# A change to a kernel

A Trainium2 kernel in Tile. Each change is traced through the code before it is run; then its result is given, and at the end why.

## The inputs

From the reference program:

~~~python
kernel_name = 'mk_gnn_resnorm_d1_gnn_128_8f17db'
def setup_inputs(seed: int = 0):
    np.random.seed(seed)
    _w = jnp.asarray
    def _rec_inputs():
        import jax
        import jax.numpy as jnp
        _gk = jax.random.key(seed)
        x = -0.0008691 + 1 * jax.random.normal(jax.random.fold_in(_gk, 1), (50000, 128), jnp.float32)
        _s = jax.random.randint(jax.random.fold_in(_gk, 2), (800000,), 0, 50000, jnp.int32)
        _d = jax.random.randint(jax.random.fold_in(_gk, 3), (800000,), 0, 50000, jnp.int32)
        _loop = jnp.arange(50000, dtype=jnp.int32)
        src = jnp.concatenate([_s, _d, _loop])
        dst = jnp.concatenate([_d, _s, _loop])
        _o = jnp.argsort(dst, stable=True)
        src = src[_o]
        dst = dst[_o]
        edge_type_2 = jax.random.randint(jax.random.fold_in(_gk, 12), (1650000,), 0, 2, jnp.int32)
        return x, src, dst, edge_type_2
    x, src, dst, edge_type_2 = _rec_inputs()
    def _L0_gnn_setup():
        import jax, jax.numpy as jnp
        import numpy as np
        IN_DIM = 128
        OUT_DIM = 128
        N_NODES = 10000
        N_EDGES = 640000
        key = jax.random.key(seed)
        ks = jax.random.split(key, 9)
        X = jax.random.normal(ks[0], (N_NODES, IN_DIM), dtype=jnp.float32)
        edge_index = jax.random.randint(ks[1], (2, N_EDGES), 0, N_NODES, dtype=jnp.int64)
        edge_types = jax.random.randint(ks[2], (N_EDGES,), 0, 2, dtype=jnp.int64)
        s = 1.0 / np.sqrt(IN_DIM)
        W_data = jax.random.uniform(ks[3], (OUT_DIM, IN_DIM), minval=-s, maxval=s, dtype=jnp.float32)
        b_data = jax.random.uniform(ks[4], (OUT_DIM,), minval=-s, maxval=s, dtype=jnp.float32)
        W_control = jax.random.uniform(ks[5], (OUT_DIM, IN_DIM), minval=-s, maxval=s, dtype=jnp.float32)
        b_control = jax.random.uniform(ks[6], (OUT_DIM,), minval=-s, maxval=s, dtype=jnp.float32)
        W_self = jax.random.uniform(ks[7], (OUT_DIM, IN_DIM), minval=-s, maxval=s, dtype=jnp.float32)
        b_self = jax.random.uniform(ks[8], (OUT_DIM,), minval=-s, maxval=s, dtype=jnp.float32)
        return {'X': X, 'edge_index': edge_index, 'edge_types': edge_types, 'W_data': W_data, 'b_data': b_data, 'W_control': W_control, 'b_control': b_control, 'W_self': W_self, 'b_self': b_self}
    _L0_gnn_all = _L0_gnn_setup()
    _L0_gnn_in = {k: v for k, v in _L0_gnn_all.items() if k in ('W_data', 'b_data', 'W_control', 'b_control', 'W_self', 'b_self', )}
    del _L0_gnn_all
    return {
        "x": x,
        "src": src,
        "dst": dst,
        "edge_type_2": edge_type_2,
        "L0_gnn_W_data": _L0_gnn_in["W_data"],
        "L0_gnn_b_data": _L0_gnn_in["b_data"],
        "L0_gnn_W_control": _L0_gnn_in["W_control"],
        "L0_gnn_b_control": _L0_gnn_in["b_control"],
        "L0_gnn_W_self": _L0_gnn_in["W_self"],
        "L0_gnn_b_self": _L0_gnn_in["b_self"],
    }
~~~

## The kernel

This version passes the check below.

~~~python
import numpy as np
from contextlib import ExitStack
from itertools import zip_longest
import concourse.bacc as bacc
import concourse.bass as bass
import concourse.tile as tile
from concourse import mybir
from concourse._compat import with_exitstack
from concourse.bass_utils import run_bass_kernel_spmd
from concourse.masks import make_identity
F32 = mybir.dt.float32
BF16 = mybir.dt.bfloat16
U8 = mybir.dt.uint8
I32 = mybir.dt.int32
AF = mybir.ActivationFunctionType
ALU = mybir.AluOpType
AX = mybir.AxisListType
SP = mybir.EngineType.SP
DVE = mybir.EngineType.DVE
ACT = mybir.EngineType.Activation
N = 50000
D = 128
ROW = 4 * D
E = 1650000
P = 128
EPS = 1e-5
CH = 128
DST_PAD = 65536
R = 12
W = 60
Q = 2
PASS = 6
B = 112
C = R * Q
F = 43
TURNS = (34, 35)
S = sum(TURNS)
LOADS = 3
BEGIN = (0, -(-Q * TURNS[0] // 4) * 4)
X = BEGIN[1] + -(-Q * TURNS[1] // 4) * 4
R1 = R + 1
C1 = Q * R1
SIZES = [P] * R
SIZE = sum(SIZES)
CE = Q * SIZE
BE = CE + Q * (F + S)
NBLK = 2 + (E - CE) // BE
REST = E - CE - (NBLK - 2) * BE
REST_ROWS = [min(n, max(0, REST - q * SIZE - sum(SIZES[:r]))) for q in range(Q) for r, n in enumerate(SIZES)]
RCH = sum(n > 0 for n in REST_ROWS)
assert len(SIZES) == R and sum(REST_ROWS) == REST
GB = 10
GROUPS = -(-NBLK // GB)
GC = GB * C1
AHEAD = 2
SLOTS = 10
RAHEAD = 5
LOOP = 2048.0
COLS = 256
U = 35
CPP = -(-(-(-E // CH) + U) // P)
NCH = CPP * P
EPAD = NCH * CH
BIG = 16384.0
NB = 125
BLOCKS = N // NB
G = 8
BGROUPS = BLOCKS // G
QB = -(-BLOCKS // P)
assert NB * BLOCKS == N and G * BGROUPS == BLOCKS and (QB * P) % G == 0 and NCH < BIG
TBL = GROUPS * GB
GS = GB * Q
SPAN = 4
WIDE = SPAN * B
WG = -(-NBLK // SPAN)
CLAMPED = "it was clamped to this"
def plain(b):
    return b == 0 or b >= NBLK - 1
def row_bcast(ap, n=P):
    return bass.AP(tensor=ap.tensor, offset=ap.offset, ap=[[0, n], *ap.ap])
def straight(ctx, tc, c, x, x_t, edges_t, edges_f, src_x, dst_first, first_p, out):
    nc = tc.nc
    keep = ctx.enter_context(tc.tile_pool(name="keep", bufs=1))
    keep_ps = ctx.enter_context(tc.tile_pool(name="keep_ps", bufs=1, space=bass.MemoryType.PSUM))
    dram = ctx.enter_context(tc.tile_pool(name="vdram", bufs=2, space=bass.MemoryType.DRAM))
    eds = ctx.enter_context(tc.tile_pool(name="eds", bufs=2))
    ohp = ctx.enter_context(tc.tile_pool(name="ohp", bufs=AHEAD + 1))
    gat = ctx.enter_context(tc.tile_pool(name="gat", bufs=SLOTS))
    fil = ctx.enter_context(tc.tile_pool(name="fil", bufs=2))
    stp = ctx.enter_context(tc.tile_pool(name="stp", bufs=3))
    ps = ctx.enter_context(tc.tile_pool(name="ps", bufs=4, space=bass.MemoryType.PSUM))
    ps_r = ctx.enter_context(tc.tile_pool(name="ps_r", bufs=1, space=bass.MemoryType.PSUM))
    ps_l = ctx.enter_context(tc.tile_pool(name="ps_l", bufs=1, space=bass.MemoryType.PSUM))
    ps_o = ctx.enter_context(tc.tile_pool(name="ps_o", bufs=1, space=bass.MemoryType.PSUM))
    ctx.enter_context(tc.manual_schedule())
    idx0 = keep.tile([P, C1], I32, name="idx0")
    nc.sync.dma_start(idx0, edges_t[:, :C1])
    num = keep.tile([P, 2 * W], F32, name="num")
    nc.gpsimd.iota(num, pattern=[[1, 2 * W]], base=0, channel_multiplier=0,
                   allow_small_or_imprecise_dtypes=True)
    FILL = Q * F + C1
    small = keep_ps.tile([P, 2 * W + F + 2 * FILL + 2], F32, name="small")
    num_ps, rank_no_ps = small[:, :2 * W], small[:, 2 * W:2 * W + F]
    lists = [small[:, 2 * W + F + i * FILL:][:, :FILL] for i in range(2)]
    sums_at = [small[:Q * F, 2 * W + F + 2 * FILL + i:][:, :1] for i in range(2)]
    ones_b = keep.tile([P, P], BF16, name="ones_b")
    nc.vector.memset(ones_b, 1.0)
    below = keep.tile([P, P], BF16, name="below")
    nc.gpsimd.affine_select(out=below, in_=ones_b, pattern=[[1, P]], compare_op=ALU.is_gt, fill=0.0,
                            base=0, channel_multiplier=-1)
    nc.vector.tensor_copy(num_ps, num)
    rank_no = keep.tile([P, F], F32, name="rank_no")
    nc.vector.tensor_scalar(rank_no, num[:, :F], -LOOP, None, op0=ALU.add)
    nc.vector.tensor_copy(rank_no_ps, rank_no)
    node_no = keep.tile([Q * F, 2 * P], F32, name="node_no")
    nc.gpsimd.iota(node_no, pattern=[[1, 2 * P]], base=0, channel_multiplier=0,
                   allow_small_or_imprecise_dtypes=True)
    to_row = keep.tile([P, 2, P], BF16, name="to_row")
    nc.vector.memset(to_row, 0.0)
    for t in range(2):
        nc.vector.memset(to_row[:, t, t:t + 1], 1.0)
    bias = keep.tile([3, D], F32, name="bias")
    for i, b in enumerate((c["b_data"], c["b_ctrl"], c["b_self"])):
        nc.scalar.dma_start(bias[i:i + 1, :], row_bcast(b, 1))
    loads = {}
    col_g, rk_g, stay_g, v_g, cb_g, vp_g, vd_g = {}, {}, {}, {}, {}, {}, {}
    stats = keep.tile([P, 2, 2, GROUPS], F32, name="stats")
    nc.vector.memset(stats, 0.0)
    loops = keep.tile([P, GROUPS], F32, name="loops")
    one_g = {}
    def load_edges(g):
        t = eds.tile([1, GB * X], I32, name="one_g")
        nc.sync.dma_start(t, src_x[None, g * GB * X:(g + 1) * GB * X])
        one_g[g] = t
        t = eds.tile([P, 3, GB, C1], I32, name="sdt", bufs=1)
        nc.sync.dma_start(t.rearrange("p m b c -> p (m b c)"), edges_t[:, g * 3 * GC:(g + 1) * 3 * GC])
        f = eds.tile([GS, 3, F], I32, name="sdt_f", bufs=1)
        nc.sync.dma_start(f.rearrange("s m f -> s (m f)"), edges_f[g * GS:(g + 1) * GS, :])
        loads[g] = {n: t[:, m] for m, n in enumerate("sdt")} | {n + "f": f[:, m] for m, n in enumerate("sdt")}
    load_edges(0)
    BL = TBL
    first_i = keep.tile([P, BL, Q], I32, name="first_i")
    nc.sync.dma_start(first_i.rearrange("p b q -> p (b q)"), row_bcast(dst_first))
    base = keep.tile([P, BL, 1], F32, name="base")
    nc.vector.tensor_scalar(base, first_i[:, :, 0:1], 0.0, float(N - B), op0=ALU.max, op1=ALU.min)
    nc.vector.memset(base[:, 0:1, :], 0.0)
    nc.vector.memset(base[:, NBLK - 1:, :], float(N - B))
    begin = keep.tile([P, BL, Q], F32, name="begin")
    nc.vector.tensor_tensor(begin, first_i, base.to_broadcast([P, BL, Q]), op=ALU.subtract)
    nc.vector.tensor_scalar(begin, begin, 0.0, float(B - W), op0=ALU.max, op1=ALU.min)
    two_p = keep.tile([GS, 2, GROUPS], I32, name="two_p")
    nc.sync.dma_start(two_p, first_p.rearrange("s (m g) -> s m g", m=2))
    base_p = keep.tile([GS, GROUPS], F32, name="base_p")
    nc.vector.tensor_scalar(base_p, two_p[:, 1, :], 0.0, float(N - B), op0=ALU.max, op1=ALU.min)
    begin_p = keep.tile([GS, GROUPS], F32, name="begin_p")
    nc.vector.tensor_tensor(begin_p, two_p[:, 0, :], base_p, op=ALU.subtract)
    nc.vector.tensor_scalar(begin_p, begin_p, 0.0, float(B - W), op0=ALU.max, op1=ALU.min)
    nc.vector.tensor_tensor(begin_p, begin_p, base_p, op=ALU.add)
    wide = keep.tile([1, WG, SPAN], F32, name="wide")
    bases_f = keep.tile([1, WG * SPAN], F32, name="bases_f")
    nc.vector.memset(bases_f, float(N - B))
    nc.vector.tensor_copy(bases_f[:, :NBLK], base[0:1, :NBLK, 0])
    first_of_span = bases_f.rearrange("o (w s) -> o w s", s=SPAN)
    nc.vector.tensor_scalar(wide, first_of_span[:, :, 0:1].to_broadcast([1, WG, SPAN]), float(N - WIDE), None, op0=ALU.min)
    within = keep.tile([1, WG, SPAN], F32, name="within")
    nc.vector.tensor_tensor(within, first_of_span, wide, op=ALU.subtract)
    at_i = keep.tile([1, WG * SPAN, 4], I32, name="at_i")
    nc.vector.tensor_copy(at_i[:, :NBLK, :Q], begin[0:1, :NBLK, :])
    nc.vector.tensor_scalar(at_i[:, :, 3], within.rearrange("o w s -> o (w s)"), 0.0, float(WIDE - B), op0=ALU.max, op1=ALU.min)
    nc.vector.tensor_tensor(begin, begin, base.to_broadcast([P, BL, Q]), op=ALU.add)
    base_i = keep.tile([1, WG, 2 * SPAN], I32, name="base_i")
    nc.vector.tensor_scalar(base_i[:, :, 0], wide[:, :, 0], 4.0, None, op0=ALU.mult)
    nc.vector.tensor_scalar(base_i[:, :, 1:1 + SPAN], first_of_span, float(ROW), None, op0=ALU.mult)
    shift = keep.tile([1, NBLK], F32, name="shift")
    nc.vector.memset(shift, 0.0)
    nc.vector.tensor_tensor(shift[:, 1:], base[0:1, 1:NBLK, 0], base[0:1, :NBLK - 1, 0], op=ALU.subtract)
    nc.vector.tensor_scalar(at_i[:, :NBLK, 2], shift, 0.0, float(B), op0=ALU.max, op1=ALU.min)
    RING = 3
    sums = [keep.tile([P, 3, 2 * B], F32, name=f"sums{i}") for i in range(RING)]
    def clear_sums():
        for t in sums:
            nc.vector.memset(t, 0.0)
            nc.vector.memset(t[0:3, 2, :], 1.0)
            nc.vector.memset(t[0:2, 2, :], 0.0)
    def columns_of(d, t, first, name):
        rel = eds.tile(list(d.shape), F32, name="rel" + name, bufs=1)
        for r, a, f in first(rel, d):
            nc.vector.tensor_tensor(r, a, f, op=ALU.subtract)
        col = eds.tile(list(d.shape), F32, name="col" + name, bufs=1 if name else 2)
        nc.vector.tensor_scalar(col, t, 0.0, float(W), op0=ALU.not_equal, op1=ALU.mult)
        nc.vector.tensor_tensor(col, col, rel, op=ALU.add)
        return col, rel
    def check(d, rel, at, name):
        chk = eds.tile(list(d.shape), F32, name="chk" + name, bufs=1)
        nc.vector.scalar_tensor_tensor(chk, d, float(DST_PAD), rel, op0=ALU.is_lt, op1=ALU.mult)
        axes = AX.XY if len(d.shape) == 3 else AX.X
        nc.vector.tensor_reduce(at[0], chk, axes, ALU.min)
        nc.vector.tensor_reduce(at[1], chk, axes, ALU.max)
    def packed(src, col, name):
        lim = eds.tile(list(col.shape), F32, name="lim" + name, bufs=1)
        nc.vector.tensor_scalar(lim, col, 0.0, float(COLS - 1), op0=ALU.max, op1=ALU.min)
        v = eds.tile(list(col.shape), F32, name="v" + name)
        nc.vector.scalar_tensor_tensor(v, src, float(COLS), lim, op0=ALU.mult, op1=ALU.add)
        return v
    def columns(g):
        a = loads.pop(g)
        first = begin[:, g * GB:(g + 1) * GB, :]
        steps = "p b (q r) -> p b q r"
        def first_of(rel, d):
            yield (rel.rearrange(steps, r=R1), d.rearrange(steps, r=R1),
                   first[:, :, :, None].to_broadcast([P, GB, Q, R1]))
        def first_of_f(rel, d):
            yield rel, d, begin_p[:, g:g + 1].to_broadcast([GS, F])
        h = eds.tile([P, GB, Q, R1], BF16, name="h_loop", bufs=1)
        nc.vector.memset(h, 0.0)
        nc.vector.tensor_tensor(h[:, :, :, :R], a["s"].rearrange(steps, r=R1)[:, :, :, :R],
                                a["d"].rearrange(steps, r=R1)[:, :, :, :R], op=ALU.is_equal)
        rank = ps_r.tile([P, GB * Q, R1], F32, name="rank")
        hs_ = h.rearrange("p b q r -> p (b q) r")
        nc.tensor.matmul(rank, below, hs_, start=True, stop=False)
        for r in range(R):
            nc.tensor.matmul(rank[:, :, r + 1:], ones_b, hs_[:, :, r:r + 1].to_broadcast([P, GB * Q, R - r]),
                             start=False, stop=r == R - 1)
        col, rel = columns_of(a["d"], a["t"], first_of, "")
        check(a["d"], rel, [stats[:, 0, m, g:g + 1] for m in range(2)], "")
        col_f, rel_f = columns_of(a["df"], a["tf"], first_of_f, "_f")
        check(a["df"], rel_f, [stats[:GS, 1, m, g:g + 1] for m in range(2)], "_f")
        v = packed(a["s"], col, "")
        v_f = packed(a["sf"], col_f, "_f")
        cb = eds.tile([P, GB, C1], F32, name="cb")
        nc.vector.tensor_scalar(cb, a["t"], 0.0, float(P), op0=ALU.not_equal, op1=ALU.mult)
        nc.vector.tensor_tensor(cb, cb, a["d"], op=ALU.add)
        nc.vector.tensor_tensor(cb, cb, base[:, g * GB:(g + 1) * GB, :].to_broadcast([P, GB, C1]), op=ALU.subtract)
        rk = eds.tile([P, GB, C1], F32, name="rk")
        nc.vector.scalar_tensor_tensor(rk.rearrange("p b c -> p (b c)"), h.rearrange("p b q r -> p (b q r)"), -LOOP,
                                       rank.rearrange("p s r -> p (s r)"), op0=ALU.mult, op1=ALU.add)
        at = Q if g == 0 else 0
        n = (min((g + 1) * GB, NBLK - 1) - g * GB) * Q
        if n > at:
            nc.vector.tensor_reduce(loops[:, g:g + 1], rank[:, at:n, R:], AX.XY, ALU.min)
        else:
            nc.vector.memset(loops[:, g:g + 1], float(F))
        stay = eds.tile([P, GB, C1], F32, name="stay")
        nc.vector.scalar_tensor_tensor(stay, rk, F - LOOP, v, op0=ALU.is_ge, op1=ALU.mult)
        col_g[g], rk_g[g], stay_g[g], cb_g[g], vp_g[g] = col, rk, stay, cb, v_f
        if g == GROUPS - 1:
            idxs[NBLK - 1] = a["s"][:, NBLK - 1 - g * GB, :]
    def spread_out(g):
        vd_g[g] = dram.tile([GS * F], F32, name="vd")
        nc.sync.dma_start(vd_g[g].rearrange("(s f) -> s f", f=F), vp_g.pop(g))
    def spread_in(g):
        v = eds.tile([P, GB, Q, F], F32, name="vf_all")
        nc.sync.dma_start(v.rearrange("p b q f -> p (b q f)"), row_bcast(vd_g.pop(g)))
        v_g[g] = v
    def fill(b):
        if plain(b):
            return
        g, i = divmod(b, GB)
        two = lists[b % 2]
        vf, cb = two[:, :Q * F], two[:, Q * F:]
        nc.vector.tensor_copy(vf, v_g[g][:, i].rearrange("p q f -> p (q f)"))
        nc.vector.tensor_copy(cb, cb_g[g][:, i, :])
        m = fil.tile([P, C1, F], F32, name="m", bufs=1)
        nc.vector.tensor_tensor(m, rk_g[g][:, i, :, None].to_broadcast([P, C1, F]),
                                rank_no_ps[:, None, :].to_broadcast([P, C1, F]), op=ALU.is_equal)
        new = fil.tile([P, C1, F], F32, name="new", bufs=1)
        nc.vector.tensor_tensor(new.rearrange("p (q r) f -> p q r f", r=R1), m.rearrange("p (q r) f -> p q r f", r=R1),
                                vf.rearrange("p (q f) -> p q f", f=F)[:, :, None, :].to_broadcast([P, Q, R1, F]),
                                op=ALU.mult)
        v = fil.tile([P, C1], F32, name="v_new")
        nc.vector.tensor_reduce(v, new, AX.X, ALU.add)
        vi = fil.tile([P, C1], I32, name="vi")
        nc.vector.tensor_tensor(vi, v, stay_g[g][:, i, :], op=ALU.add)
        idx = fil.tile([P, C1], I32, name="idx", bufs=RAHEAD + 2)
        nc.vector.tensor_single_scalar(idx, vi, COLS.bit_length() - 1, op=ALU.logical_shift_right)
        nc.vector.scalar_tensor_tensor(col_g[g][:, i, :], idx, -float(COLS), vi, op0=ALU.mult, op1=ALU.add)
        idxs[b] = idx
        old = fil.tile([P, C1, F], F32, name="old", bufs=1)
        nc.vector.tensor_tensor(old, m, cb[:, :, None].to_broadcast([P, C1, F]), op=ALU.mult)
        by = fil.tile([P, Q, F], BF16, name="by")
        with nc.allow_low_precision(reason="whole numbers below 256, one of them not 0"):
            nc.vector.tensor_reduce(by, old.rearrange("p (q r) f -> p q f r", r=R1), AX.X, ALU.add)
        bys[b] = by
    def left_out_columns(b):
        if not plain(b):
            pc = sums_at[b % 2]
            nc.tensor.matmul(pc, bys.pop(b).rearrange("p q f -> p (q f)"), ones_b[:, 0:1], start=True, stop=True)
            pcs[b] = pc
    def left_out_matrix(b):
        if not plain(b):
            z = fil.tile([Q * F, 2, P], BF16, name="z", bufs=RAHEAD + 1)
            at = fil.tile([Q * F, 1], F32, name="at")
            nc.vector.tensor_copy(at, pcs.pop(b))
            nc.vector.tensor_scalar(z.rearrange("p t n -> p (t n)"), node_no, at, None, op0=ALU.is_equal)
            zs[b] = z
    def left_out_numbers(b):
        if not plain(b):
            z = zs.pop(b)
            pl = ps_l.tile([P, 3, P], F32, name="pl")
            nc.tensor.matmul(pl[:, :2, :].rearrange("p t n -> p (t n)"), ones_b[:Q * F, :],
                             z.rearrange("p t n -> p (t n)"), start=True, stop=True)
            for t in range(2):
                nc.tensor.matmul(pl[:, 2, :], to_row[:Q * F, t, :], z[:, t, :], start=t == 0, stop=t == 1)
            pls[b] = pl
    def left_out_rows(b):
        if not plain(b):
            rows = pls[b][:, :2, :B]
            nc.vector.tensor_tensor(rows, rows, xTs[b][:, None, :].to_broadcast([P, 2, B]), op=ALU.mult)
    def chunks_of(b, q):
        n = RCH if b == NBLK - 1 else C if b < NBLK else 0
        return range(q * R, max(q * R, min((q + 1) * R, n)))
    def column(k):
        return k // R * R1 + k % R
    def steps_of(b):
        return [q for q in range(Q) if len(chunks_of(b, q))]
    def passes_of(b):
        for p in range(C // PASS):
            q = p * PASS // R
            yield q, [k for k in chunks_of(b, q) if k // PASS == p]
    idxs = {0: idx0}
    bys, pcs, zs, pls, bases, ats, ys = {}, {}, {}, {}, {}, {}, {}
    ohs, cnts, accs, xTs, pos, hs, mvs, sds, os_ = {}, {}, {}, {}, {}, {}, {}, {}, {}
    x_t_bytes = x_t.bitcast(U8)
    out_bytes = out.rearrange("n d -> (n d)").bitcast(U8)
    wides, places = {}, {}
    def window(b):
        if b % SPAN:
            return
        n = min(SPAN, NBLK - b)
        w = b // SPAN
        _, regs = nc.values_load_multi_w_load_instructions(
            base_i[0:1, w, :1 + n], engines=[SP], min_val=0, max_val=(N - B) * ROW,
            skip_runtime_bounds_check_because=CLAMPED)
        for i in range(n):
            bases[b + i] = regs[1 + i]
        at = nc.s_assert_within(regs[0], 0, (N - WIDE) * 4, skip_runtime_bounds_check_because=CLAMPED)
        xw = stp.tile([P, WIDE], F32, name="xw")
        nc.sync.dma_start(xw.bitcast(U8), x_t_bytes[:, bass.ds(at, 4 * WIDE)])
        wides[w] = xw
    def positions(b):
        _, regs = nc.values_load_multi_w_load_instructions(
            at_i[0:1, b, :], engines=[DVE], min_val=0, max_val=WIDE - B, skip_runtime_bounds_check_because=CLAMPED)
        tops = [B - W] * Q + [B, WIDE - B]
        places[b] = [nc.s_assert_within(r, 0, top, skip_runtime_bounds_check_because=CLAMPED)
                     for r, top in zip(regs, tops)]
        xT = stp.tile([P, B], F32, name="xT", bufs=5)
        nc.vector.tensor_copy(xT, wides[b // SPAN][:, bass.ds(places[b][3], B)])
        xTs[b] = xT
    def onehot(b):
        g, i = divmod(b, GB)
        oh = ohp.tile([P, C1, 2 * W], F32, name="oh")
        nc.vector.tensor_tensor(oh, col_g[g][:, i, :, None].to_broadcast([P, C1, 2 * W]),
                                num_ps[:, None, :].to_broadcast([P, C1, 2 * W]), op=ALU.is_equal)
        ohs[b] = oh
    def counts(b):
        cnt = ohp.tile([P, Q, 2 * W], BF16, name="cnt")
        with nc.allow_low_precision(reason="whole numbers up to R1"):
            nc.vector.tensor_reduce(cnt, ohs[b].rearrange("p (q r) w -> p q w r", r=R1), AX.X, ALU.add)
        cnts[b] = cnt
    ROW_SLOTS = AHEAD + 2
    RANGE = dict(min_val=0, max_val=(N - 1) * ROW, skip_runtime_bounds_check_because="where a node's row is")
    x_bytes = x.rearrange("n d -> (n d)").bitcast(U8)[None, :]
    fetched = [[tc.alloc_semaphore(f"fetched{j}_{i}") for i in range(ROW_SLOTS)] for j in range(2)]
    def offsets(b):
        if not plain(b):
            g, i = divmod(b, GB)
            ats[b] = stp.tile([1, X], I32, name="at_x", bufs=AHEAD + 2)
            nc.vector.tensor_scalar(ats[b], one_g[g][:, i * X:(i + 1) * X], float(ROW), None, op0=ALU.mult)
    def part_of(n, part):
        return -(-n * part // (4 * LOADS)) * 4 if part < LOADS else n
    def single_rows(b, part):
        if part == 0:
            ys[b] = stp.tile([S, Q, D], F32, name="yx", bufs=ROW_SLOTS)
        both = []
        for j, (eng, dma) in enumerate(((SP, nc.sync), (ACT, nc.scalar))):
            n = Q * TURNS[j]
            k0, k1 = part_of(n, part), part_of(n, part + 1)
            at = BEGIN[j]
            _, rows = nc.values_load_multi_w_load_instructions(ats[b][0:1, at + k0:at + k1], engines=[eng], **RANGE)
            both.append([(dma, fetched[j][b % ROW_SLOTS], *divmod(k0 + k, TURNS[j]), sum(TURNS[:j]), row)
                         for k, row in enumerate(rows)])
        for pair in zip_longest(*both):
            for dma, sem, q, k, at, row in filter(None, pair):
                copy = dma.dma_start(ys[b][at + k:at + k + 1, q, :].bitcast(U8), x_bytes[:, bass.ds(row, ROW)])
                copy.then_inc(sem, 16)
                tc.no_tile_sem_insts.add(copy.ins.name)
                tc.add_to_no_dep_group(f"single{b}", copy.ins)
    def rows_fetched(b):
        times = len(range(b % ROW_SLOTS or ROW_SLOTS, b + 1, ROW_SLOTS))
        for j in range(2):
            wait = nc.tensor.wait_ge(fetched[j][b % ROW_SLOTS], 16 * Q * TURNS[j] * times)
        tc.declare_fence(wait.ins, group=f"single{b}")
    landed = [tc.alloc_semaphore(f"landed{i}") for i in range(SLOTS)]
    seen = [0] * SLOTS
    pass_no = [0]
    x_rows = x.bitcast(U8)
    def gathers(b, ks):
        i = pass_no[0] % SLOTS
        pass_no[0] += 1
        y = gat.tile([P, PASS, D], F32, name="y")
        for k in ks:
            r = REST_ROWS[k] if b == NBLK - 1 else SIZES[k % R]
            copy = nc.gpsimd.indirect_dma_start(
                out=y[:r, k % PASS, :].bitcast(U8), out_offset=None, in_=x_rows,
                in_offset=bass.IndirectOffsetOnAxis(ap=idxs[b][:r, column(k):column(k) + 1], axis=0))
            copy.then_inc(landed[i], 16)
            tc.no_tile_sem_insts.add(copy.ins.name)
            tc.add_to_no_dep_group(f"rows{b}_{ks[0]}", copy.ins)
        seen[i] += 16 * len(ks)
        wait = nc.tensor.wait_ge(landed[i], seen[i])
        tc.declare_fence(wait.ins, group=f"rows{b}_{ks[0]}")
        return y
    def products(b, q, ks):
        y = gathers(b, ks)
        of_step = chunks_of(b, q)
        if ks[0] == of_step[0]:
            accs[b, q] = ps.tile([P, 3, W], F32, name="acc")
        acc = accs[b, q]
        for k in ks:
            r = REST_ROWS[k] if b == NBLK - 1 else SIZES[k % R]
            nc.tensor.matmul(acc[:, :2, :].rearrange("p t w -> p (t w)"), y[:r, k % PASS, :], ohs[b][:r, column(k), :],
                             start=k == of_step[0], stop=plain(b) and k == of_step[-1])
        if ks[-1] == of_step[-1]:
            if not plain(b):
                if q == 0:
                    rows_fetched(b)
                nc.tensor.matmul(acc[:, :2, :].rearrange("p t w -> p (t w)"), ys[b][:, q, :],
                                 ohs[b][:S, q * R1 + R, :], start=False, stop=True)
            for t in range(2):
                nc.tensor.matmul(acc[:, 2, :], to_row[:, t, :], cnts[b][:, q, t * W:(t + 1) * W],
                                 start=t == 0, stop=t == 1)
    def add(b, q):
        part = sums[b % RING][:, :, bass.ds(places[b][q], W)]
        nc.vector.tensor_tensor(part, accs.pop((b, q)), part, op=ALU.add)
    def begin_sums(b):
        part = sums[b % RING][:, :, :B]
        if b == 0:
            return
        old = sums[(b - 1) % RING][:, :, bass.ds(places[b][2], B)]
        if plain(b):
            nc.vector.tensor_copy(part, old)
        else:
            nc.vector.tensor_tensor(part, pls.pop(b)[:, :, :B], old, op=ALU.add)
    def layer(b):
        a = sums[b % RING]
        both = ps_o.tile([B, 2, D], F32, name="po")
        po, xT = both[:, 0, :], xTs.pop(b)
        nc.tensor.transpose(both[:, 1, :], xT, c["ident"])
        nc.tensor.matmul(po, xT, c["wselfT"], start=True, stop=False)
        nc.tensor.matmul(po, a[0:3, 2, :B], bias, start=False, stop=False)
        for t in range(2):
            nc.tensor.matmul(po, a[:, t, :B], c["wmsgT"][:, t * D:(t + 1) * D], start=False, stop=t == 1)
        pos[b] = both
    def moments(b):
        h = stp.tile([B, D], F32, name="h", bufs=4)
        po = pos.pop(b)
        nc.vector.tensor_copy(h, po[:, 1, :])
        nc.vector.scalar_tensor_tensor(h, po[:, 0, :], 0.0, h, op0=ALU.max, op1=ALU.add)
        st = stp.tile([B, 6], F32, name="st")
        nc.vector.bn_stats(st, h)
        if b % 2 == 0:
            mvs[b // 2] = stp.tile([B, 2, 2], F32, name="mv")
        mv = mvs[b // 2][:, b % 2, :]
        nc.vector.bn_aggr(mv, st)
        hs[b] = h
    def pair(b):
        return range(b // 2 * 2, b + 1) if b % 2 == 1 or b == NBLK - 1 else ()
    def root(bs):
        sd = stp.tile([B, 2], F32, name="sd")
        nc.scalar.activation(sd[:, :len(bs)], mvs[bs[0] // 2][:, :len(bs), 1], AF.Sqrt, bias=c["eps"][:B, :])
        sds[bs[0] // 2] = sd
    def store(bs):
        mv = mvs.pop(bs[0] // 2)
        rstd = stp.tile([B, 2], F32, name="rstd")
        nc.vector.reciprocal(rstd[:, :len(bs)], sds.pop(bs[0] // 2)[:, :len(bs)])
        for i, b in enumerate(bs):
            o = stp.tile([B, D], F32, name="o", bufs=4)
            nc.vector.tensor_scalar(o, hs.pop(b), mv[:, i, 0:1], rstd[:, i:i + 1], op0=ALU.subtract, op1=ALU.mult)
            os_[b] = o
    def store_rows(b):
        rows = out_bytes[bass.ds(bases.pop(b), B * ROW)].rearrange("(p e) -> p e", e=ROW)
        nc.sync.dma_start(rows, os_.pop(b).bitcast(U8))
    def find_bad():
        ones = keep.tile([P, 1], F32, name="ones")
        nc.vector.memset(ones, 1.0)
        mm = keep.tile([P, 2], F32, name="mm")
        nc.vector.tensor_reduce(mm[:, 0:1], stats[:, :, 0, :], AX.XY, ALU.min)
        nc.vector.tensor_reduce(mm[:, 1:2], stats[:, :, 1, :], AX.XY, ALU.max)
        bad = keep.tile([P, 3], F32, name="bad")
        least = keep.tile([P, 1], F32, name="least")
        nc.vector.tensor_reduce(least, loops, AX.X, ALU.min)
        nc.vector.tensor_scalar(bad[:, 2:3], least, float(F), None, op0=ALU.is_lt)
        nc.vector.tensor_scalar(bad[:, 0:1], mm[:, 0:1], 0.0, None, op0=ALU.is_lt)
        nc.vector.tensor_scalar(bad[:, 1:2], mm[:, 1:2], float(W), None, op0=ALU.is_ge)
        gap = keep.tile([1, 5], F32, name="gap")
        nc.vector.tensor_reduce(gap[:, 3:4], within.rearrange("o w s -> o (w s)")[:, :NBLK], AX.X, ALU.min)
        nc.vector.tensor_reduce(gap[:, 4:5], within.rearrange("o w s -> o (w s)")[:, :NBLK], AX.X, ALU.max)
        nc.vector.tensor_scalar(gap[:, 3:4], gap[:, 3:4], 0.0, None, op0=ALU.is_lt)
        nc.vector.tensor_scalar(gap[:, 4:5], gap[:, 4:5], float(WIDE - B), None, op0=ALU.is_gt)
        nc.vector.tensor_reduce(gap[:, 0:1], shift, AX.X, ALU.min)
        nc.vector.tensor_reduce(gap[:, 1:2], shift, AX.X, ALU.max)
        nc.vector.tensor_scalar(gap[:, 0:1], gap[:, 0:1], 0.0, None, op0=ALU.is_lt)
        nc.vector.tensor_scalar(gap[:, 1:2], gap[:, 1:2], float(B), None, op0=ALU.is_gt)
        pb = ps_o.tile([B, 2, D], F32, name="po")[:, 0, :]
        nc.tensor.matmul(pb[:3, 0:1], bad, ones, start=True, stop=True)
        both = keep.tile([3, 1], F32, name="both")
        nc.vector.tensor_copy(both, pb[:3, 0:1])
        pc = ps_o.tile([B, 2, D], F32, name="po")[:, 0, :]
        nc.tensor.matmul(pc[:1, 0:1], both, ones[:3, 0:1], start=True, stop=True)
        nc.vector.tensor_copy(gap[:, 2:3], pc[:1, 0:1])
        total = keep.tile([1, 1], F32, name="total")
        nc.vector.tensor_reduce(total, gap, AX.X, ALU.add)
        nc.vector.tensor_copy(c["bad"], total)
    for b in range(1, AHEAD + 1):
        offsets(b)
    columns(0)
    spread_out(0)
    spread_in(0)
    window(0)
    fill(1)
    left_out_columns(1)
    left_out_matrix(1)
    positions(0)
    onehot(0)
    counts(0)
    clear_sums()
    fill(2)
    for b in range(1, AHEAD):
        onehot(b)
        counts(b)
        for part in range(LOADS):
            single_rows(b, part)
    made, fresh = 2, [2]
    ready = []
    for b in range(NBLK + 1):
        if b == NBLK - 1:
            find_bad()
        if b + 3 < NBLK:
            window(b + 3)
        g, i = divmod(b, GB)
        if i == 0 and g + 1 < GROUPS:
            load_edges(g + 1)
        if i == 2 and g + 1 < GROUPS:
            spread_out(g + 1)
        if i == 3 and g + 1 < GROUPS:
            spread_in(g + 1)
        if b > 0:
            add(b - 1, steps_of(b - 1)[-1])
        if b < NBLK:
            begin_sums(b)
        offsets(b + AHEAD + 1)
        if b + AHEAD < NBLK:
            onehot(b + AHEAD)
            counts(b + AHEAD)
        last = steps_of(b)[-1:]
        for q, (step, ks) in enumerate(passes_of(b)):
            if ks:
                products(b, step, ks)
            if q == 0:
                due, fresh = fresh, range(made + 1, min(b + RAHEAD, made + 2, NBLK - 1) + 1)
                made += len(fresh)
                for f in due:
                    left_out_columns(f)
                for f in fresh:
                    fill(f)
            if q == 1 and b > 0:
                layer(b - 1)
            if q == 1:
                left_out_numbers(b + 1)
            if ks and step not in last and ks[-1] == chunks_of(b, step)[-1]:
                add(b, step)
            if q == 1 and b > 0:
                moments(b - 1)
            if q == 1:
                for f in due:
                    left_out_matrix(f)
            if q == 1 and b + 1 < NBLK:
                positions(b + 1)
                left_out_rows(b + 1)
            if q == 2 and i == 1 and g + 1 < GROUPS:
                columns(g + 1)
            if q == 1 and b > 1 and pair(b - 2):
                store(pair(b - 2))
                ready.extend(pair(b - 2))
            if q < LOADS and not plain(b + AHEAD):
                single_rows(b + AHEAD, q)
            if q == 3 and b > 0 and pair(b - 1):
                root(pair(b - 1))
            if q == 3 and ready:
                store_rows(ready.pop(0))
    store(pair(NBLK - 1))
    for b in (*ready, *pair(NBLK - 1)):
        store_rows(b)
def general(ctx, tc, c, x, src, dst, etype, out):
    nc = tc.nc
    ident, eps, wmsgT, wselfT = c["ident"], c["eps"], c["wmsgT"], c["wselfT"]
    const = ctx.enter_context(tc.tile_pool(name="gen", bufs=1))
    dram = ctx.enter_context(tc.tile_pool(name="dram", bufs=1, space=bass.MemoryType.DRAM))
    table = dram.tile([N, 2 * D], F32, name="table")
    cext = dram.tile([2, NCH], F32, name="cext")
    bounds = dram.tile([2, QB * P], I32, name="bounds")
    node = const.tile([P, NB], F32, name="node")
    nc.gpsimd.iota(node, pattern=[[1, NB]], base=0, channel_multiplier=0,
                   allow_small_or_imprecise_dtypes=True)
    base = const.tile([P, BLOCKS], F32, name="base")
    nc.gpsimd.iota(base, pattern=[[NB, BLOCKS]], base=0, channel_multiplier=0,
                   allow_small_or_imprecise_dtypes=True)
    bmsg = const.tile([P, 2, D], F32, name="bmsg")
    bself = const.tile([P, D], F32, name="bself")
    nc.sync.dma_start(bmsg[:, 0, :], row_bcast(c["b_data"]))
    nc.sync.dma_start(bmsg[:, 1, :], row_bcast(c["b_ctrl"]))
    nc.sync.dma_start(bself, row_bcast(c["b_self"]))
    first_t = const.tile([1, QB * P], I32, name="first_t")
    last_t = const.tile([1, QB * P], I32, name="last_t")
    most_t = const.tile([1, QB * P // G], I32, name="most_t")
    with tc.tile_pool(name="tab", bufs=2) as tab, \
            tc.tile_pool(name="rng", bufs=2) as rng, \
            tc.tile_pool(name="rng1", bufs=1) as rng1, \
            tc.tile_pool(name="tab_ps", bufs=2, space=bass.MemoryType.PSUM) as tab_ps:
        cmm = rng1.tile([P, 2, CPP], F32, name="cmm")
        dst_c = dst.rearrange("(p c e) -> p c e", p=P, e=CH)
        PART = 26
        for c0 in range(0, CPP, PART):
            c1 = min(c0 + PART, CPP)
            d_sb = rng.tile([P, PART, CH], I32, name="d_sb")
            nc.scalar.dma_start(d_sb[:, :c1 - c0, :], dst_c[:, c0:c1, :])
            nc.vector.tensor_reduce(cmm[:, 0, c0:c1], d_sb[:, :c1 - c0, :], AX.X, ALU.min)
            nc.vector.tensor_reduce(cmm[:, 1, c0:c1], d_sb[:, :c1 - c0, :], AX.X, ALU.max)
        nc.scalar.dma_start(cext.rearrange("m (p c) -> p m c", p=P), cmm)
        lo = rng1.tile([P, QB], F32, name="lo")
        hi = rng1.tile([P, QB], F32, name="hi")
        nc.gpsimd.iota(lo, pattern=[[P * NB, QB]], base=0, channel_multiplier=NB,
                       allow_small_or_imprecise_dtypes=True)
        nc.vector.tensor_scalar(hi, lo, float(NB), None, op0=ALU.add)
        PIECES = 8
        W = NCH // PIECES
        part_f = rng1.tile([P, QB, PIECES], F32, name="part_f")
        part_l = rng1.tile([P, QB, PIECES], F32, name="part_l")
        for i in range(PIECES):
            ext = rng.tile([P, 2, W], F32, name="ext")
            for m in range(2):
                nc.scalar.dma_start(ext[:, m, :], row_bcast(cext[m, i * W:(i + 1) * W]))
            num_f = rng.tile([P, W], F32, name="num_f")
            nc.gpsimd.iota(num_f, pattern=[[1, W]], base=i * W - int(BIG), channel_multiplier=0,
                           allow_small_or_imprecise_dtypes=True)
            num_l = rng.tile([P, W], F32, name="num_l")
            nc.gpsimd.iota(num_l, pattern=[[1, W]], base=i * W + 1, channel_multiplier=0,
                           allow_small_or_imprecise_dtypes=True)
            for q in range(QB):
                s_f = rng.tile([P, W], F32, name="s_f")
                nc.vector.scalar_tensor_tensor(s_f, ext[:, 1, :], lo[:, q:q + 1], num_f,
                                               op0=ALU.is_ge, op1=ALU.mult)
                nc.vector.tensor_reduce(part_f[:, q, i:i + 1], s_f, AX.X, ALU.min)
                s_l = rng.tile([P, W], F32, name="s_l")
                nc.vector.scalar_tensor_tensor(s_l, ext[:, 0, :], hi[:, q:q + 1], num_l,
                                               op0=ALU.is_lt, op1=ALU.mult)
                nc.vector.tensor_reduce(part_l[:, q, i:i + 1], s_l, AX.X, ALU.max)
        fl = rng1.tile([P, 2, QB], F32, name="fl")
        nc.vector.tensor_reduce(fl[:, 0, :], part_f, AX.X, ALU.min)
        nc.vector.tensor_reduce(fl[:, 1, :], part_l, AX.X, ALU.max)
        fl_i = rng1.tile([P, 2, QB], I32, name="fl_i")
        nc.vector.tensor_scalar(fl_i[:, 0, :], fl[:, 0, :], BIG, None, op0=ALU.add)
        nc.vector.tensor_copy(fl_i[:, 1, :], fl[:, 1, :])
        with nc.allow_non_contiguous_dma(reason="a few numbers"):
            for m in range(2):
                nc.scalar.dma_start(bounds[m].rearrange("(q p) -> p q", p=P), fl_i[:, m, :])
        nc.scalar.dma_start(first_t, bounds[0:1, :])
        nc.scalar.dma_start(last_t, bounds[1:2, :])
        span = rng1.tile([1, QB * P], F32, name="span")
        nc.vector.tensor_tensor(span, last_t, first_t, op=ALU.subtract)
        nc.vector.tensor_reduce(most_t, span.rearrange("o (g j) -> o g j", j=G), AX.X, ALU.max)
        J = 10
        rows = P * J
        def messages(x_sb, y_sb, np_, js):
            for j0 in range(0, js, 2):
                n = min(2, js - j0)
                pt = tab_ps.tile([P, 2, P], F32, name="pt")
                for j in range(n):
                    nc.tensor.transpose(pt[:, j, :np_], x_sb[:np_, j0 + j, :], ident[:np_, :np_])
                xT = tab.tile([P, 2, P], F32, name="xT")
                nc.scalar.copy(xT[:, :n, :np_], pt[:, :n, :np_])
                py = tab_ps.tile([P, 2, 2 * D], F32, name="py")
                for j in range(n):
                    nc.tensor.matmul(py[:np_, j, :], xT[:, j, :np_], wmsgT, start=True, stop=True)
                    nc.vector.tensor_tensor(y_sb[:np_, j0 + j, :], py[:np_, j, :],
                                            bmsg[:np_].rearrange("p t d -> p (t d)"), op=ALU.add)
        for r0 in range(0, N, rows):
            n = min(rows, N - r0)
            np_, js = (P, J) if n == rows else (n, 1)
            assert np_ <= P
            x_sb = tab.tile([P, J, D], F32, name="x_sb")
            nc.sync.dma_start(x_sb[:np_, :js, :],
                              x[r0:r0 + n, :].rearrange("(p j) d -> p j d", j=js))
            y_sb = tab.tile([P, J, 2 * D], F32, name="y_sb")
            messages(x_sb, y_sb, np_, js)
            nc.sync.dma_start(table[r0:r0 + n, :].rearrange("(p j) d -> p j d", j=js),
                              y_sb[:np_, :js, :])
    table_rows = table.rearrange("n (t d) -> (n t) d", t=2)
    grp = ctx.enter_context(tc.tile_pool(name="grp", bufs=2))
    idxp = ctx.enter_context(tc.tile_pool(name="idxp", bufs=G))
    ohp = ctx.enter_context(tc.tile_pool(name="ohp", bufs=2))
    gat = ctx.enter_context(tc.tile_pool(name="gat", bufs=2 * U))
    ps = ctx.enter_context(tc.tile_pool(name="ps", bufs=2, space=bass.MemoryType.PSUM))
    ps_t = ctx.enter_context(tc.tile_pool(name="ps_t", bufs=2, space=bass.MemoryType.PSUM))
    CHUNK_OK = "the search for it gives no other number"
    def unit(first, lo_col, acc_ps, started):
        def load(ap, name):
            t = idxp.tile([P, U], I32, name=name)
            nc.sync.dma_start(t, ap[bass.ds(first * CH, U * CH)].rearrange("(p k) -> p k", k=U))
            return t
        s, t, d = load(src, "s"), load(etype, "t"), load(dst, "d")
        ctl = idxp.tile([P, U], F32, name="ctl")
        nc.vector.tensor_scalar(ctl, t, 0.0, None, op0=ALU.not_equal)
        idx = idxp.tile([P, U], I32, name="idx")
        nc.vector.scalar_tensor_tensor(idx, s, 2.0, ctl, op0=ALU.mult, op1=ALU.add)
        rel = idxp.tile([P, U], F32, name="rel")
        nc.vector.tensor_scalar(rel, d, lo_col, None, op0=ALU.subtract)
        oh = ohp.tile([P, U, NB], F32, name="oh")
        nc.vector.tensor_tensor(oh, rel[:, :, None].to_broadcast([P, U, NB]),
                                node[:, None, :].to_broadcast([P, U, NB]), op=ALU.is_equal)
        for k in range(U):
            y = gat.tile([P, D], F32, name="y")
            nc.gpsimd.indirect_dma_start(
                out=y, out_offset=None, in_=table_rows,
                in_offset=bass.IndirectOffsetOnAxis(ap=idx[:, k:k + 1], axis=0))
            nc.tensor.matmul(acc_ps, oh[:, k, :], y, start=not started and k == 0, stop=k == U - 1)
    with tc.For_i(0, BGROUPS, 1) as g:
        x_g = grp.tile([NB, G, D], F32, name="x_g")
        nc.scalar.dma_start(x_g, x[bass.ds(g * (G * NB), G * NB), :].rearrange("(j p) d -> p j d", p=NB))
        lo_g = grp.tile([P, G], F32, name="lo_g")
        nc.vector.tensor_copy(lo_g, base[:, bass.ds(g * G, G)])
        acc = grp.tile([NB, G, D], F32, name="acc")
        for j in range(G):
            first = nc.values_load(first_t[0:1, bass.ds(g * G + j, 1)], engines=[SP], min_val=0,
                                   max_val=NCH - U, skip_runtime_bounds_check_because=CHUNK_OK)
            px = ps_t.tile([P, NB], F32, name="px")
            nc.tensor.transpose(px, x_g[:, j, :], ident[:NB, :NB])
            xT_b = grp.tile([P, NB], F32, name="xT_b")
            nc.scalar.copy(xT_b, px)
            pa = ps.tile([NB, D], F32, name="pa")
            nc.tensor.matmul(pa, xT_b, wselfT, start=True, stop=False)
            unit(first, lo_g[:, j:j + 1], pa, True)
            nc.vector.tensor_tensor(acc[:, j, :], pa, bself[:NB, :], op=ALU.add)
        most = nc.values_load(most_t[0:1, bass.ds(g, 1)], min_val=-NCH, max_val=NCH,
                              skip_runtime_bounds_check_because=CHUNK_OK)
        with tc.If(most > U):
            with tc.For_i(0, G, 1) as j:
                lo_j = grp.tile([P, 1], F32, name="lo_j")
                nc.vector.tensor_copy(lo_j, lo_g[:, bass.ds(j, 1)])
                b = g * G + j
                f = nc.values_load(first_t[0:1, bass.ds(b, 1)], min_val=0, max_val=NCH - U,
                                   skip_runtime_bounds_check_because=CHUNK_OK)
                e = nc.values_load(last_t[0:1, bass.ds(b, 1)], min_val=0, max_val=NCH - U,
                                   skip_runtime_bounds_check_because=CHUNK_OK)
                with tc.For_i(f + U, e, U) as c:
                    pr = ps.tile([NB, D], F32, name="pr")
                    c = nc.s_assert_within(c, 0, NCH - U, skip_runtime_bounds_check_because=CHUNK_OK)
                    unit(c, lo_j, pr, False)
                    nc.vector.tensor_tensor(acc[:, bass.ds(j, 1), :], acc[:, bass.ds(j, 1), :],
                                            pr[:, None, :], op=ALU.add)
        h = grp.tile([NB, G, D], F32, name="h")
        nc.vector.scalar_tensor_tensor(h, acc, 0.0, x_g, op0=ALU.max, op1=ALU.add)
        mv = grp.tile([NB, G, 2], F32, name="mv")
        for j in range(G):
            st = grp.tile([NB, 6], F32, name="st")
            nc.vector.bn_stats(st, h[:, j, :])
            nc.vector.bn_aggr(mv[:, j, :], st)
        sd = grp.tile([NB, G], F32, name="sd")
        nc.scalar.activation(sd, mv[:, :, 1], AF.Sqrt, bias=eps[:NB, :])
        rstd = grp.tile([NB, G], F32, name="rstd")
        nc.vector.reciprocal(rstd, sd)
        o = grp.tile([NB, G, D], F32, name="o")
        for j in range(G):
            nc.vector.tensor_scalar(o[:, j, :], h[:, j, :], mv[:, j, 0:1], rstd[:, j:j + 1],
                                    op0=ALU.subtract, op1=ALU.mult)
        nc.sync.dma_start(out[bass.ds(g * (G * NB), G * NB), :].rearrange("(j p) d -> p j d", p=NB), o)
@with_exitstack
def gnn_resnorm(
    ctx: ExitStack,
    tc: tile.TileContext,
    x: bass.AP,
    x_t: bass.AP,
    edges_t: bass.AP,
    edges_f: bass.AP,
    src_x: bass.AP,
    dst_first: bass.AP,
    first_p: bass.AP,
    src: bass.AP,
    dst: bass.AP,
    etype: bass.AP,
    w_data: bass.AP,
    b_data: bass.AP,
    w_ctrl: bass.AP,
    b_ctrl: bass.AP,
    w_self: bass.AP,
    b_self: bass.AP,
    out: bass.AP,
):
    nc = tc.nc
    const = ctx.enter_context(tc.tile_pool(name="const", bufs=1))
    ident = const.tile([P, P], F32, name="ident")
    make_identity(nc, ident)
    eps = const.tile([P, 1], F32, name="eps")
    nc.vector.memset(eps, EPS)
    wmsgT = const.tile([P, 2 * D], F32, name="wmsgT")
    wselfT = const.tile([P, D], F32, name="wselfT")
    w_all = const.tile([P, 3, D], F32, name="w_all")
    with tc.tile_pool(name="wts_ps", bufs=3, space=bass.MemoryType.PSUM) as wts_ps:
        for i, (w, o) in enumerate(((w_data, wmsgT[:, :D]), (w_ctrl, wmsgT[:, D:]), (w_self, wselfT))):
            w_sb = w_all[:, i, :]
            nc.scalar.dma_start(w_sb, w)
            pw = wts_ps.tile([P, D], F32, name="pw")
            nc.tensor.transpose(pw, w_sb, ident)
            nc.scalar.copy(o, pw)
    bad = const.tile([1, 1], I32, name="bad")
    c = dict(ident=ident, eps=eps, wmsgT=wmsgT, wselfT=wselfT, bad=bad,
             b_data=b_data, b_ctrl=b_ctrl, b_self=b_self)
    with ExitStack() as own:
        straight(own, tc, c, x, x_t, edges_t, edges_f, src_x, dst_first, first_p, out)
    found = nc.values_load(bad, min_val=0, max_val=4 * P,
                           skip_runtime_bounds_check_because="a count of at most 3 * P + 2")
    with tc.If(found > 0):
        with ExitStack() as own:
            general(own, tc, c, x, src, dst, etype, out)
_FLOATS = ["x", "L0_gnn_W_data", "L0_gnn_b_data", "L0_gnn_W_control", "L0_gnn_b_control",
           "L0_gnn_W_self", "L0_gnn_b_self"]
def kernel(**inputs):
    arrays = {k: np.ascontiguousarray(inputs[k], dtype=np.float32) for k in _FLOATS}
    lists, fillers = [], []
    for k, pad in (("src", 0), ("dst", DST_PAD), ("edge_type_2", 0)):
        a = np.asarray(inputs[k], dtype=np.int32)
        arrays[k] = np.pad(a, (0, EPAD - E), constant_values=pad)
        a = np.pad(a, (0, CE + (TBL - 1) * BE - E), constant_values=pad)
        rest = a[CE:].reshape(TBL - 1, BE)
        steps = rest.reshape(TBL - 1, Q, SIZE + F + S)
        cols = np.full((TBL, Q, R1, P), pad, np.int32)
        for r, n in enumerate(SIZES):
            at = sum(SIZES[:r])
            cols[0, :, r, :n] = a[:CE].reshape(Q, SIZE)[:, at:at + n]
            cols[1:, :, r, :n] = steps[:, :, at:at + n]
            cols[NBLK - 1, :, r, :n] = rest[NBLK - 2, :CE].reshape(Q, SIZE)[:, at:at + n]
        cols[1:NBLK - 1, :, R, :S] = steps[:NBLK - 2, :, SIZE + F:]
        fills = np.full((TBL, Q, F), pad, np.int32)
        fills[1:NBLK - 1] = steps[:NBLK - 2, :, SIZE:SIZE + F]
        ones = np.full((TBL, X), pad, np.int32)
        single = steps[:, :, SIZE + F:]
        for j, n in enumerate(TURNS):
            ones[1:, BEGIN[j]:BEGIN[j] + Q * n] = single[:, :, sum(TURNS[:j]):][:, :, :n].reshape(TBL - 1, Q * n)
        firsts = np.ascontiguousarray(cols[:, :, 0, 0])
        lists.append(cols.reshape(TBL * C1, P).T.reshape(P, GROUPS, GC))
        fillers.append(fills.reshape(TBL * Q, F))
        if k == "src":
            arrays["src_x"] = ones.reshape(-1)
        if k == "dst":
            arrays["dst_first"] = firsts.reshape(-1)
            both = np.stack([firsts, np.repeat(firsts[:, :1], Q, 1)]).reshape(2, GROUPS, GS)
            arrays["first_p"] = np.ascontiguousarray(both.transpose(2, 0, 1).reshape(GS, 2 * GROUPS))
    arrays["edges_t"] = np.ascontiguousarray(np.stack(lists, axis=2).reshape(P, GROUPS * 3 * GC))
    arrays["edges_f"] = np.ascontiguousarray(np.concatenate(fillers, axis=1))
    arrays["x_t"] = np.ascontiguousarray(arrays["x"].T)
    nc = bacc.Bacc("TRN2", target_bir_lowering=False, num_devices=1)
    ap = {k: nc.dram_tensor(f"in_{k}", a.shape, mybir.dt.from_np(a.dtype), kind="ExternalInput").ap()
          for k, a in arrays.items()}
    out = nc.dram_tensor("out_0", (N, D), F32, kind="ExternalOutput").ap()
    with tile.TileContext(nc) as tc:
        gnn_resnorm(tc, ap["x"], ap["x_t"], ap["edges_t"], ap["edges_f"], ap["src_x"], ap["dst_first"], ap["first_p"],
                    ap["src"], ap["dst"], ap["edge_type_2"],
                    ap["L0_gnn_W_data"], ap["L0_gnn_b_data"], ap["L0_gnn_W_control"],
                    ap["L0_gnn_b_control"], ap["L0_gnn_W_self"], ap["L0_gnn_b_self"], out)
    r = run_bass_kernel_spmd(nc, [{f"in_{k}": a for k, a in arrays.items()}], core_ids=[0])
    return r.results[0]["out_0"]
~~~

## The check

Each version is built for the chip and then run in the instruction-level simulator with its race detector on. The run must end, and the outputs must be finite and agree with the reference within bounds. A version can fail by a data race, a semaphore race, a deadlock, NaN or inf, wrong values, a read of memory that it has not written, or a refusal by the build. The simulator fills memory that was never written with NaN and refuses most reads of bytes that still belong to an earlier tile. Tile gives a tile its slot at its first write; tiles of one tag take their slots in the order in which the code first writes them, while other ready work may be reordered; a deadlock over slots is found when the kernel is built. The race detector takes semaphore waits and drains, with what follows from them, as order. Queue order serves between TensorE's matmuls and transposes, except in the row-tile case below; on another engine it does not order a compute instruction's write after an earlier compute instruction's read, whatever the distance. It also counts as data races, when nothing orders them, two engines on one PSUM bank and 32-partition quadrant, reads included; two matmuls from different row tiles of one tiling mode into one bank and quadrant; and two Pool instructions in which different Q7 cores both read or both write the same 16 partitions, the cores being counted from each operand's start partition. A wait on an engine's compute instruction covers its earlier compute instructions. Most reads of SBUF or PSUM bytes last written under another tensor's name are refused, padding included.

## Change 1, to the kernel above

~~~diff
--- before.py
+++ after.py
@@ -358,6 +358,7 @@
             nc.vector.tensor_reduce(cnt, ohs[b].rearrange("p (q r) w -> p q w r", r=R1), AX.X, ALU.add)
         cnts[b] = cnt
     ROW_SLOTS = AHEAD + 2
+    FLIGHT = 6
     RANGE = dict(min_val=0, max_val=(N - 1) * ROW, skip_runtime_bounds_check_because="where a node's row is")
     x_bytes = x.rearrange("n d -> (n d)").bitcast(U8)[None, :]
     fetched = [[tc.alloc_semaphore(f"fetched{j}_{i}") for i in range(ROW_SLOTS)] for j in range(2)]
@@ -368,6 +369,8 @@
             nc.vector.tensor_scalar(ats[b], one_g[g][:, i * X:(i + 1) * X], float(ROW), None, op0=ALU.mult)
     def part_of(n, part):
         return -(-n * part // (4 * LOADS)) * 4 if part < LOADS else n
+    def times_of(b):
+        return len(range(b % ROW_SLOTS or ROW_SLOTS, b + 1, ROW_SLOTS))
     def single_rows(b, part):
         if part == 0:
             ys[b] = stp.tile([S, Q, D], F32, name="yx", bufs=ROW_SLOTS)
@@ -377,18 +380,21 @@
             k0, k1 = part_of(n, part), part_of(n, part + 1)
             at = BEGIN[j]
             _, rows = nc.values_load_multi_w_load_instructions(ats[b][0:1, at + k0:at + k1], engines=[eng], **RANGE)
-            both.append([(dma, fetched[j][b % ROW_SLOTS], *divmod(k0 + k, TURNS[j]), sum(TURNS[:j]), row)
+            past = n * (times_of(b) - 1)
+            both.append([(dma, fetched[j][b % ROW_SLOTS], *divmod(k0 + k, TURNS[j]), sum(TURNS[:j]), row,
+                          16 * (past + k0 + k) - FLIGHT if k0 + k >= FLIGHT else 0)
                          for k, row in enumerate(rows)])
         for pair in zip_longest(*both):
-            for dma, sem, q, k, at, row in filter(None, pair):
+            for dma, sem, q, k, at, row, due in filter(None, pair):
                 copy = dma.dma_start(ys[b][at + k:at + k + 1, q, :].bitcast(U8), x_bytes[:, bass.ds(row, ROW)])
+                if due > 0:
+                    copy._wait_ge(sem, due)
                 copy.then_inc(sem, 16)
                 tc.no_tile_sem_insts.add(copy.ins.name)
                 tc.add_to_no_dep_group(f"single{b}", copy.ins)
     def rows_fetched(b):
-        times = len(range(b % ROW_SLOTS or ROW_SLOTS, b + 1, ROW_SLOTS))
         for j in range(2):
-            wait = nc.tensor.wait_ge(fetched[j][b % ROW_SLOTS], 16 * Q * TURNS[j] * times)
+            wait = nc.tensor.wait_ge(fetched[j][b % ROW_SLOTS], 16 * Q * TURNS[j] * times_of(b))
         tc.declare_fence(wait.ins, group=f"single{b}")
     landed = [tc.alloc_semaphore(f"landed{i}") for i in range(SLOTS)]
     seen = [0] * SLOTS
~~~

### Trace

1. The diff, in order.
- `FLIGHT = 6`: a new constant.
- `times_of(b)`: the old `times` expression, moved into a helper.
- `single_rows`: `past` is computed and each tuple gains a seventh field, `16 * (past + k0 + k) - FLIGHT`, or 0 below index 6.
- The copy loop unpacks `due` and calls `copy._wait_ge(sem, due)` before `then_inc(sem, 16)`. It touches semaphores `fetched[j][b % 4]`.
- `rows_fetched`: the same wait value, through the helper.
No tile, tag, shape, PSUM bank or DRAM index changes.

2. Is the helper equal to the old count? ROW_SLOTS is 4. For b=1, `range(1, 2, 4)` gives 1. For b=4, `b % 4` is 0, so the start is 4 and the count is 1. For b=5, `range(1, 6, 4)` gives 2. For b=8, `range(4, 9, 4)` gives 2. Block 0 is plain and issues nothing, and the `or ROW_SLOTS` start skips it. The PE wait for b=1 is 16·68·1 = 1088 on SP and 16·70 = 1120 on ACT, as before. The helper is defined in the same function ahead of both users. This hunk changes no value.

3. Does `past + k0 + k` count the copies issued earlier on that semaphore? On SP, n = 68: `part_of` gives 0, ceil(68/12)·4 = 24, ceil(136/12)·4 = 48, then 68. On ACT, n = 70: 0, 24, 48, 70. The parts are issued in order 0, 1, 2 and `k` runs within a part, so `k0 + k` is the index inside the block. For b=1, SP index 6 gets due = 96 - 6 = 90. The first copy of part 1 (index 24) gets 384 - 6 = 378. The last copy, index 67, gets 1072 - 6 = 1066. For b=5, past = 68, and index 6 gets 16·74 - 6 = 1178. A late regular block, b=497, has times 125, past = 68·124 = 8432, and index 67 gets 16·8499 - 6 = 135978. Its PE total is 16·8500 = 136000, so the range of values is no larger than before. The count m is exact: each copy waits for 16m - 6 after m copies were issued.

4. Can a copy wait for itself or for something behind it? The m earlier copies on that semaphore come from the same issuing engine and lie ahead in its stream. They supply 16m in total, above 16m - 6. The other issuing engine has its own `fetched[j]`. The first six copies of each block carry no added wait. The previous round's 16·past was also awaited by PE before its rows were used. No cycle forms, and the last wait, 1066 against an available 1072, can be met.

5. Is the new wait placed on an engine allowed to hold it? It belongs to a DMA issued from SP or ACT. The Trainium skill's DMA page says that DMA engines do not wait and that the issuing sequencer does so before dispatch. A wait on an SP or ACT DMA is therefore meaningful. The copy still writes one 512-byte row of `ys[b]` as uint8 from `x_bytes`, with unchanged operands. The printed lines do not show how the builder combines this wait with Tile's own, so no refusal can be derived here.

6. What exactly does a value of 16m - 6 identify? Each copy moves one row between `[1, 512]` byte views. The first non-size-1 dimension could be split, or the row could stay on one engine. The Trainium skill's DMA page says that HWDGE uses k ≤ 16 engines, each posting +1 when its data has landed, while the sequencer writes the remaining 16 - k immediately. If k = 1, the value is 15m plus the number landed, and 16m - 6 means that at most six rows are outstanding. That explains subtracting FLIGHT outside the multiplication: it is a throttle on copies in flight.

7. Which increments can meet it? Take b=1 on SP at index 6: copies 0 to 5 are issued with no waits among them and contribute 96. The wait asks for 90. With k = 1 the 15·6 = 90 immediate units alone pass it and no landing is needed. At index 7 the wait asks for 106. Seven copies give 105 at once, so one landing is required, and it may belong to any of copies 0 to 6. At index 67, 1066 against 1005 immediate units needs 61 landings out of 67, again an unspecified set. With a k of 6 or more, the six missing units may belong to one copy or be spread over several. The DMA page says that completion is not FIFO per issuing engine and that an intermediate value does not say which bytes have landed.

8. Is the set fixed if increments are counted as whole sixteens? Leaving out one of the m copies gives 16m - 16, less than 16m - 6, so then every earlier copy would be required and the wait would have one meaning. That view closes the question only if a DMA's 16 is indivisible. The skill describes it as separate unit writes from engines that finish independently, so the ambiguity remains under the stated semantics.

9. Does any data use rely on the partial value? PE reads `ys[b]` after `rows_fetched`, at 1088 or 1120 times the round, which is the full sum. For the next round, b+4 writes the same `yx` slot. Its new tile needs the old readers released, and those matmuls follow the PE wait. Increments for b+4 thus follow the full wait for b, and the full waits keep a single meaning. The copies in one block write different `[at + k, q]` rows: SP rows 0 to 33 and ACT rows 34 to 68, for q = 0 and 1. No stale row or value error follows from the throttle. Only the added waits are ambiguous.

10. Is there a knock-on in queue order? SP also issues `window`, `load_edges`, `spread_out` and `store_rows`, and ACT issues `root`. They now sit behind throttled copies. Those copies depend only on earlier ones whose tile slots and offsets were already obtained, so this delays work without closing a loop.

11. Weighing: counts, slots and final fences hold, and neither deadlock nor wrong data follows. The fault met first is the throttle wait, already present in block 1 from index 6 on. It asks for a value inside the last increments of several unordered DMAs on one semaphore, so different increments can meet it. A checker tracking the unit increments should refuse it. The remaining doubt is whether each DMA's 16 is treated as one step, which would make the version pass. The forecast is a semaphore race.

Verdict before the run: it fails with a semaphore race (chance of passing: 36 in 100).

### Result

The version failed with a semaphore race.

~~~text
SemaphoreRace: Activation (I-444) waits for semaphore $105 fetched1_1 >= 90, which can be met part-way through Activation (I-432) (incremented it to 16), Activation (I-434) (incremented it to 32), Activation (I-436) (incremented it to 48), Activation (I-438) (incremented it to 64), Activation (I-440) (incremented it to 80), Activation (I-442) (incremented it to 96): on hardware the wait may pass before all of it has landed.
~~~

## Why change 1 failed

Another version passed the same check. Against the failing version (the hunks that bear on the fault; one other is left out):

~~~diff
--- before.py
+++ after.py
@@ -358,10 +358,17 @@
             nc.vector.tensor_reduce(cnt, ohs[b].rearrange("p (q r) w -> p q w r", r=R1), AX.X, ALU.add)
         cnts[b] = cnt
     ROW_SLOTS = AHEAD + 2
-    FLIGHT = 6
     RANGE = dict(min_val=0, max_val=(N - 1) * ROW, skip_runtime_bounds_check_because="where a node's row is")
     x_bytes = x.rearrange("n d -> (n d)").bitcast(U8)[None, :]
-    fetched = [[tc.alloc_semaphore(f"fetched{j}_{i}") for i in range(ROW_SLOTS)] for j in range(2)]
+    FLIGHT, RINGS = 3, 3
+    fetched = [[[tc.alloc_semaphore(f"fetched{j}_{i}_{r}") for r in range(RINGS)] for i in range(ROW_SLOTS)]
+               for j in range(2)]
+    def ring_of(k):
+        return k // FLIGHT % RINGS
+    def fetched_by(j, b, r, end):
+        before = len(range(b % ROW_SLOTS or ROW_SLOTS, b, ROW_SLOTS))
+        n = sum(ring_of(k) == r for k in range(Q * TURNS[j]))
+        return 16 * (before * n + sum(ring_of(k) == r for k in range(end)))
     def offsets(b):
         if not plain(b):
             g, i = divmod(b, GB)
@@ -380,21 +385,23 @@
             k0, k1 = part_of(n, part), part_of(n, part + 1)
             at = BEGIN[j]
             _, rows = nc.values_load_multi_w_load_instructions(ats[b][0:1, at + k0:at + k1], engines=[eng], **RANGE)
-            past = n * (times_of(b) - 1)
-            both.append([(dma, fetched[j][b % ROW_SLOTS], *divmod(k0 + k, TURNS[j]), sum(TURNS[:j]), row,
-                          16 * (past + k0 + k) - FLIGHT if k0 + k >= FLIGHT else 0)
-                         for k, row in enumerate(rows)])
+            both.append([(dma, j, k0 + k, row) for k, row in enumerate(rows)])
         for pair in zip_longest(*both):
-            for dma, sem, q, k, at, row, due in filter(None, pair):
-                copy = dma.dma_start(ys[b][at + k:at + k + 1, q, :].bitcast(U8), x_bytes[:, bass.ds(row, ROW)])
-                if due > 0:
-                    copy._wait_ge(sem, due)
-                copy.then_inc(sem, 16)
+            for dma, j, n, row in filter(None, pair):
+                q, k = divmod(n, TURNS[j])
+                at = sum(TURNS[:j]) + k
+                copy = dma.dma_start(ys[b][at:at + 1, q, :].bitcast(U8), x_bytes[:, bass.ds(row, ROW)])
+                sems = fetched[j][b % ROW_SLOTS]
+                if n % FLIGHT == 0 and n >= 2 * FLIGHT:
+                    r = ring_of(n - 2 * FLIGHT)
+                    copy._wait_ge(sems[r], fetched_by(j, b, r, n))
+                copy.then_inc(sems[ring_of(n)], 16)
                 tc.no_tile_sem_insts.add(copy.ins.name)
                 tc.add_to_no_dep_group(f"single{b}", copy.ins)
     def rows_fetched(b):
         for j in range(2):
-            wait = nc.tensor.wait_ge(fetched[j][b % ROW_SLOTS], 16 * Q * TURNS[j] * times_of(b))
+            for r, sem in enumerate(fetched[j][b % ROW_SLOTS]):
+                wait = nc.tensor.wait_ge(sem, fetched_by(j, b, r, Q * TURNS[j]))
         tc.declare_fence(wait.ins, group=f"single{b}")
     landed = [tc.alloc_semaphore(f"landed{i}") for i in range(SLOTS)]
     seen = [0] * SLOTS
~~~

The deciding rule comes from the message, and the DMA page supports it: a wait must not be satisfiable part-way through a DMA's 16 units, which arrive separately. In `16 * (past + k0 + k) - FLIGHT`, block 1 on Activation at index 6 gives 16·6 − 6 = 90. The six earlier copies bring `fetched1_1` to 96 at most, so 90 can be passed with up to six units missing, from any of them. That is why the message lists all six. The SP waits use the same expression, but the message does not name them.

The repair gives each issuing engine and slot three semaphores and waits only on whole totals. At n = 6, `copy._wait_ge(sems[r], fetched_by(j, b, r, n))` waits on ring 0 for 16·3 = 48, exactly the sum of copies 0 to 2. Copies 3 to 5 count on ring 1 and copies 6 to 8 on ring 2. Ring 0's next increment, copy 9, is issued after that wait. `rows_fetched` waits for every ring's full total. This cures the ambiguity.

On a chip the early pass would only loosen the throttle (not run). No data depends on it, because `ys[b]` is read after `16 * Q * TURNS[j] * times_of(b)`, a full sum. Only the checker objects.

The trace in hindsight. Steps 6 and 7 decided it: 96 units issued, 90 awaited, and a partial value identifies no set of landed bytes. Step 9 rightly kept the data reads apart from the throttle. Recounted: 90, 106, 378, 1066, 1178, 135978 and 136000 all agree with the code. The result settles step 8's doubt, since the checker does count inside a DMA's 16. It also shows the build accepted `_wait_ge` on these copies, which step 5 left open because the builder's handling is not printed. Step 6 left k open, and the message does not fix it.

To carry over. When a change adds a wait on a semaphore shared by several DMAs in flight, check that its value is the exact total of the increments it counts, and that every other increment on it is ordered after the wait or after those counted. A value short of that total by less than 16 can be met part-way through any of the DMAs in flight.
